# A change to a kernel

A Trainium2 kernel in raw Bass. Each change is traced through the code before it is run; then its result is given, and at the end why.

## The inputs

From the reference program:

~~~python
kernel_name = 'mk_decoder_postln_d2_seqx_r4_8d17c4'
~~~

The reference program's inputs, by name, type and shape:

~~~text
x: float32 [8, 256, 256]
ctx_768: float32 [8, 256, 192]
mask_BxS_bf1: bool [8, 256]
mask_BxS2_bf1: bool [8, 256]
L0_attn_in_proj_w: float32 [1024, 256]
L0_attn_conv_w: float32 [512, 1, 4]
L0_attn_conv_b: float32 [512]
L0_attn_x_proj_w: float32 [33, 512]
L0_attn_dt_proj_w: float32 [512, 1]
L0_attn_dt_proj_b: float32 [512]
L0_attn_A_log: float32 [512, 16]
L0_attn_D: float32 [512]
L0_attn_out_proj_w: float32 [256, 512]
L0_xattn_Wq: float32 [256, 512]
L0_xattn_Wk: float32 [192, 512]
L0_xattn_Wv: float32 [192, 512]
L0_xattn_Wo: float32 [512, 256]
L0_xattn_bo: float32 [256]
L0_ffn_gate_w: float32 [16, 256]
L0_ffn_w1: float32 [16, 256, 1024]
L0_ffn_w2: float32 [16, 1024, 256]
L1_attn_ln1_scale: float32 [256]
L1_attn_ln1_bias: float32 [256]
L1_attn_wq: float32 [256, 16, 16]
L1_attn_wk: float32 [256, 16, 16]
L1_attn_wv: float32 [256, 16, 16]
L1_attn_wo: float32 [16, 16, 256]
L1_attn_ln2_scale: float32 [256]
L1_attn_ln2_bias: float32 [256]
L1_attn_w1: float32 [256, 1024]
L1_attn_b1: float32 [1024]
L1_attn_w2: float32 [1024, 256]
L1_attn_b2: float32 [256]
L1_xattn_Wq: float32 [256, 128]
L1_xattn_Wk: float32 [192, 128]
L1_xattn_Wv: float32 [192, 256]
L1_xattn_W_film_in: float32 [256, 512]
L1_xattn_b_film_in: float32 [512]
L1_xattn_W_film_out: float32 [256, 512]
L1_xattn_b_film_out: float32 [512]
L1_xattn_g_norm_in: float32 [256]
L1_xattn_b_norm_in: float32 [256]
L1_xattn_g_norm_out: float32 [256]
L1_xattn_b_norm_out: float32 [256]
L1_xattn_g_ffn: float32 [256]
L1_xattn_b_ffn: float32 [256]
L1_xattn_W1: float32 [256, 1024]
L1_xattn_b1: float32 [1024]
L1_xattn_W2: float32 [1024, 256]
L1_xattn_b2: float32 [256]
L1_xattn_log_dt: float32 [256]
L1_xattn_A_re: float32 [256, 64]
L1_xattn_A_im: float32 [256, 64]
L1_xattn_C_re: float32 [256, 64]
L1_xattn_C_im: float32 [256, 64]
L1_xattn_D_skip: float32 [256]
L1_xattn_mod_gate: float32 []
L1_ffn_w_q: float32 [256, 2048]
L1_ffn_bn_gamma: float32 [2048]
L1_ffn_bn_beta: float32 [2048]
L1_ffn_keys: float32 [8, 64, 2, 128]
L1_ffn_down_embed: float32 [4096, 256]
L1_ffn_up_embed: float32 [4096, 256]
~~~

## The kernel

This version passes the check below. Parts that the changes do not touch are left out, as marked.

~~~python
from contextlib import ExitStack, contextmanager
import numpy as np
import concourse.bass as bass
from concourse import mybir
P = 128
B, S, D = 8, 256, 256
T = B * S
NT = T // P
KD = D // P
G4 = 512
F32 = mybir.dt.float32
BF16 = mybir.dt.bfloat16
# ... lines 13 to 2186 left out
def finish_gram(nc, name, X, Z, XT, ident, XC, GS, residual, affine, needs):
    LATE = 4
    with Stage(nc, name) as st:
# ... lines 2190 to 2204 left out
        stats2_ready = st.sem("stats2_ready")
        std2_ready = st.sem("std2_ready")
        normed2 = st.sem("normed2")
        turned = st.sem("turned")
        turned_read = st.sem("turned_read")
        row_ready = st.sem("row_ready")
        row_copied = st.sem("row_copied")
        ones_ready = st.sem("ones_ready")
        centered = st.sem("centered")
        gram_ready = st.sem("gram_ready")
        dve_chain = st.sem("dve_chain")
        pool_chain = st.sem("pool_chain")
        with st.block() as block:
            @block.tensor
            def _(pe):
                def turn(t):
                    pe.wait_ge(normed2, t + 1)
                    if t >= 2:
                        pe.wait_ge(turned_read, t - 1)
                    for k in range(KD):
                        ins = pe.transpose(TP[:, t % 2, k * P:(k + 1) * P], X[:, t, k * P:(k + 1) * P], ident[:, 0:P])
                    ins.then_inc(turned, 1)
                    if t == 0:
                        pe.matmul(RP[:, 0:D], ident[:, ONES:ONES + P], X[:, 0, :], start=True, stop=True)
                        for k in range(KD):
                            ins = pe.matmul(RC[:, k:k + 1], X[:, 0, k * P:(k + 1) * P], ident[:, ONES:ONES + 1], start=True, stop=True)
                        ins.then_inc(row_ready, 1)
                def gram(t):
                    if t == 0:
                        pe.wait_ge(ones_ready, 1)
                    pe.wait_ge(centered, t + 1)
                    for m in range(KD):
                        ins = pe.matmul(GP[:, m, 0:GW_], XC[:, t, m * P:(m + 1) * P], XC[:, t, 0:GW_], start=(t == 0), stop=(t == NT - 1))
                    return ins
                needs.wait(pe)
                for t in range(NT + LATE + 1):
                    if t < NT:
                        if t >= 2:
                            pe.wait_ge(residual_read, t - 1)
                        residual(pe, t, R[:, t % 2, 0:D]).then_inc(residual_ready, 1)
                    if 0 <= t - LATE < NT:
                        turn(t - LATE)
                    if t > LATE:
                        ins = gram(t - LATE - 1)
                ins.then_inc(gram_ready, 1)
            @block.vector
            def _(v):
                ch = Chain(v, dve_chain)
                def total(t):
                    v.wait_ge(residual_ready, t + 1)
                    v.tensor_tensor(Z[:, t, :], R[:, t % 2, 0:D], Z[:, t, :], ALU.add).then_inc(residual_read, 1)
                    v.wait_ge(residual_read, t + 1)
                    ch.link(v.bn_stats(raw[:, 0, t % 2, :], Z[:, t, :]))
                    v.bn_aggr(MV[:, 0, t, :], raw[:, 0, t % 2, :]).then_inc(stats_ready, 1)
                def norm(t):
                    v.wait_ge(stats_ready, t + 1)
                    v.wait_ge(std_ready, t + 1)
                    ch.link(v.reciprocal(RS[:, 0, t:t + 1], RS[:, 0, t:t + 1]))
                    v.tensor_scalar(Z[:, t, :], Z[:, t, :], MV[:, 0, t, 0:1], RS[:, 0, t:t + 1], ALU.subtract, ALU.mult).then_inc(normed, 1)
                def join(t):
                    v.wait_ge(affine_done, t + 1)
                    ch.link(v.tensor_tensor(X[:, t, :], X[:, t, :], Z[:, t, :], ALU.add))
                    ch.link(v.bn_stats(raw[:, 1, t % 2, :], X[:, t, :]))
                    v.bn_aggr(MV[:, 1, t, :], raw[:, 1, t % 2, :]).then_inc(stats2_ready, 1)
                def norm2(t):
                    v.wait_ge(stats2_ready, t + 1)
                    v.wait_ge(std2_ready, t + 1)
                    ch.link(v.reciprocal(RS[:, 1, t:t + 1], RS[:, 1, t:t + 1]))
                    v.tensor_scalar(X[:, t, :], X[:, t, :], MV[:, 1, t, 0:1], RS[:, 1, t:t + 1], ALU.subtract, ALU.mult).then_inc(normed2, 1)
                for t in range(NT + 2):
                    if t < NT:
                        total(t)
                    if 0 <= t - 2 < NT:
                        norm2(t - 2)
                    if t < NT:
                        norm(t)
                    if 0 <= t - 1 < NT:
                        join(t - 1)
            @block.gpsimd
            def _(pool):
                ch = Chain(pool, pool_chain)
                needs.wait(pool)
                pool.memset(XC[:, :, D:GW_], 1.0).then_inc(ones_ready, 1)
                for t in range(NT + 2):
                    if t < NT:
                        pool.wait_ge(normed, t + 1)
                        ch.link(pool.tensor_tensor(Z[:, t, :], Z[:, t, :], affine[:, 0, :], ALU.mult))
                        pool.tensor_tensor(Z[:, t, :], Z[:, t, :], affine[:, 1, :], ALU.add).then_inc(affine_done, 1)
                    u = t - 2
                    if u >= 0:
                        if u == 0:
                            pool.wait_ge(row_copied, 1)
                        pool.wait_ge(normed2, u + 1)
# ... lines 2298 to 2311 stand in the diff
                                       ACT.Copy).then_inc(turned_read, 1)
                        if u == 0:
                            act.wait_ge(row_ready, 1)
                            act.activation(ROW[:], RP[:, 0:D], ACT.Copy, scale=1.0 / P).then_inc(row_copied, 1)
                act.activation(GS[:, :, D + 1], RC[:, 0:KD], ACT.Copy, scale=1.0 / P)
                act.wait_ge(gram_ready, 1)
                for m in range(KD):
                    act.activation(GS[:, m, 0:D + 1], GP[:, m, 0:D + 1], ACT.Copy, scale=1.0 / T)
def peer_sides(nc, XT, ident, SV, IV, expert_loads, inputs):
    CG = 4
    NGR = NC_ // CG
    TU = 2
    UN = NT // TU
    BANKS = 3
    CK = CG * NK
    ACCUMULATE_TO, SCALE_AT, FOLD_AT, TURN_AT, SPLIT_AT = CG, CG, 5, 6, 6
    with Stage(nc, "sides") as st:
        WQ, WQT, KEYS, BN, SPLIT, GS = inputs.WQ, inputs.WQT, inputs.KEYS, inputs.BN, inputs.SPLIT, inputs.GS
        JUNK = st.sb("JUNK", [P, 2, D])
        VAR = st.sb("VAR", [P, NC_])
        QM = st.sb("QM", [P, NC_, 2])
        SD = st.sb("SD", [P, NC_])
        MEAN = st.sb("MEAN", [P, NC_])
        SCALE = st.sb("SCALE", [P, NC_])
        SHIFT = st.sb("SHIFT", [P, NC_])
        T3 = st.sb("T3", [P, NC_, 3])
        KS = st.sb("KS", [P, 2, CG, NK])
        WT_ = st.sb("WT", [P, 2, CG // 2, D])
        WP = st.sb("WP", [P, KD, NC_ * NK])
        B0 = st.sb("B0", [P, CK])
        BX = st.sb("BX", [P, CK])
        BH = st.sb("BH", [P, 2, CK], BF16)
        BR = st.sb("BR", [P, NC_ * NK], BF16)
        ONE16 = st.sb("ONE16", [P, P], BF16)
        I32_ = st.sb("I32", [P, 2, TU, CG, PK], U32)
        AT = st.ps("AT", [P, 2, 512])
        WTP = st.ps("WTP", [P, CG // 2, D])
        TP = st.ps("TP", [P, KD, CK])
        BP = st.ps("BP", [P, 512])
        SP_ = st.ps("SP_", [P, BANKS, TU, CK])
        at_ready = st.sem("at_ready")
        at_read = st.sem("at_read")
        var_ready = st.sem("var_ready")
        std_ready = st.sem("std_ready")
        affine_ready = st.sem("affine_ready")
        shift_ready = st.sem("shift_ready")
        keys_scaled = st.sem("keys_scaled")
        bias_ready = st.sem("bias_ready")
        bias_copied = st.sem("bias_copied")
        rest_ready = st.sem("rest_ready")
        rest_copied = st.sem("rest_copied")
        bias_split = st.sem("bias_split")
        folded = st.sem("folded")
        folded_copied = st.sem("folded_copied")
        turned = st.sem("turned")
        turned_copied = st.sem("turned_copied")
        ones_ready = st.sem("ones_ready")
        sims_ready = st.sem("sims_ready")
        sims_read = st.sem("sims_read")
        index_kept = st.sem("index_kept")
        dve_chain = st.sem("dve_chain")
        def cs(g):
            return slice(g * CG, (g + 1) * CG)
        with st.block() as block:
            @block.sync
            def _(sp):
                expert_loads.issue(sp)
            @block.tensor
            def _(pe):
                def spread(c):
                    if c >= 2:
                        pe.wait_ge(at_read, c - 1)
                    for k in range(KD):
                        ins = pe.matmul(AT[:, c % 2, 0:GW_], WQ[:, k, c * P:(c + 1) * P], GS[:, k, :], start=(k == 0), stop=(k == KD - 1))
                    ins.then_inc(at_ready, 1)
                def fold(g):
                    pe.wait_ge(shift_ready, g + 1)
                    if g:
                        pe.wait_ge(bias_copied, g)
                    for i in range(CG):
# ... lines 2392 to 2895 left out
~~~

## The check

Each version is built for the chip and then run in the instruction-level simulator with its race detector on. The run must end, and the outputs must be finite and agree with the reference within bounds. A version can fail by a data race, a semaphore race, a deadlock, NaN or inf, wrong values, a read of memory that it has not written, or a refusal by the build. The simulator fills memory that was never written with NaN and refuses most reads of bytes that still belong to an earlier tile. The race detector takes semaphore waits and drains, with what follows from them, as order. Queue order serves between TensorE's matmuls and transposes, except in the row-tile case below; on another engine it does not order a compute instruction's write after an earlier compute instruction's read, whatever the distance. It also counts as data races, when nothing orders them, two engines on one PSUM bank and 32-partition quadrant, reads included; two matmuls from different row tiles of one tiling mode into one bank and quadrant; and two Pool instructions in which different Q7 cores both read or both write the same 16 partitions, the cores being counted from each operand's start partition. A wait on an engine's compute instruction covers its earlier compute instructions. Most reads of SBUF or PSUM bytes last written under another tensor's name are refused, padding included.

## Change 1, to the kernel above

~~~diff
--- before.py
+++ after.py
@@ -2298,14 +2298,14 @@
                         pool.tensor_tensor(XC[:, u, 0:D], X[:, u, :], ROW[:], ALU.subtract).then_inc(centered, 1)
             @block.scalar
             def _(act):
-                for t in range(NT + 3):
+                for t in range(NT + 4):
                     if t < NT:
                         act.wait_ge(stats_ready, t + 1)
                         act.activation(RS[:, 0, t:t + 1], MV[:, 0, t, 1:2], ACT.Sqrt, bias=ident[:, EPS5:EPS5 + 1]).then_inc(std_ready, 1)
                     if 0 <= t - 1 < NT:
                         act.wait_ge(stats2_ready, t)
                         act.activation(RS[:, 1, t - 1:t], MV[:, 1, t - 1, 1:2], ACT.Sqrt, bias=ident[:, EPS5:EPS5 + 1]).then_inc(std2_ready, 1)
-                    u = t - 3
+                    u = t - 4
                     if u >= 0:
                         act.wait_ge(turned, u + 1)
                         act.activation(XT[:, :, u * P:(u + 1) * P], TP[:, u % 2, 0:D].rearrange("p (k n) -> p k n", k=KD),
~~~

### Trace

1. The diff has two hunk lines, both in the ScalarE program of `finish_gram`.
 - `for t in range(NT + 4)` replaces `NT + 3`, giving one more trip (NT = 2048/128 = 16, so t = 0..19).
 - `u = t - 4` replaces `u = t - 3`. The wait on `turned`, the copy of TP into XT with `turned_read`, and the u == 0 block (`row_ready`, RP to ROW, `row_copied`) all move one trip later. No buffer, shape or semaphore is added.

2. Does the trip count still cover every tile? The last trip is t = 19, so u = 15, and the first is t = 4, so u = 0. That makes sixteen copies, and the slice `u * P:(u + 1) * P` ends at 2048. The guards `t < NT` and `0 <= t - 1 < NT` keep the two Sqrt parts at sixteen each. The count closes.

3. Does reuse of the two TP slots still hold? `turn(w)` waits `turned_read` >= w - 1, which is the copy of u = w - 2, now in ScalarE trip w + 2. PE runs `turn(w)` in its trip w + 4, after `residual(w + 2)` in its trip w + 2. For w = 6, ScalarE trip 8 first needs `stats_ready` 9, that is residual(8), which PE issues in trip 8, before turn(6) in trip 10. The copy u = 4 needs turn(4), in PE trip 8. No cycle comes through TP, and both directions keep their waits.

4. The other thing that moved is `row_copied`. Its only printed increment is in `if u == 0:` on ScalarE, now at t = 4. Its reader is Pool: `u = t - 2`, `if u == 0: pool.wait_ge(row_copied, 1)`, reached at Pool t = 2. Can ScalarE reach t = 4's tail while Pool stands at t = 2?

5. Pool by hand.
 - t = 0: `normed` >= 1, the affine pair, `affine_done` = 1.
 - t = 1: `affine_done` = 2.
 - t = 2: `normed` >= 3, `affine_done` = 3, then u = 0 and a wait for `row_copied` >= 1.
 Pool's t = 3, which would raise `affine_done` to 4, lies behind this wait in Pool's stream.

6. ScalarE by hand.
 - t = 0: `stats_ready` 1, `std_ready` 1. The second Sqrt is skipped.
 - t = 1: `stats_ready` 2, `stats2_ready` 1 gives `std2_ready` 1.
 - t = 2: `stats_ready` 3, `stats2_ready` 2.
 - t = 3: `stats_ready` 4, `stats2_ready` 3. u = -1, so nothing more.
 - t = 4: `stats_ready` 5, `std_ready` 5, then `act.wait_ge(stats2_ready, t)` with t = 4. Only after this come `turned` 1, the copy, `row_ready` and `row_copied`.

7. VectorE by hand. Its trip is total(t), norm2(t - 2), norm(t), join(t - 1).
 - Trip 3: total(3); norm2(1) with `std2_ready` 2; norm(3) with `std_ready` 4; join(2) with `affine_done` >= 3. Pool gave 3 before it blocked, so `stats2_ready` = 3.
 - Trip 4: total(4) needs residual(4), and PE's wait there is `residual_read` >= 3, already met. norm2(2) needs `std2_ready` 3, from ScalarE t = 3. norm(4) needs `std_ready` 5, from ScalarE t = 4's first part. join(3) then waits `affine_done` >= 4.
 `stats2_ready` = 4 comes only from join(3).

8. The cycle is then ScalarE t = 4 waits `stats2_ready` 4; VectorE join(3) waits `affine_done` 4; Pool must pass t = 2 to give that; Pool waits `row_copied` 1; ScalarE gives it only after its wait for `stats2_ready` 4. Can PE break it? PE trip 4 runs turn(0) with `normed2` 1 and raises `row_ready`, but PE never increments `row_copied`, `affine_done` or `stats2_ready`. PE then issues residual(5) and stops in gram(0) at `centered` >= 1, which Pool also holds back.

9. Check against the old distance, where u = 0 fell at t = 3. ScalarE needed only `stats2_ready` 3, which is join(2) with `affine_done` 3, and Pool gives that before its `row_copied` wait. So the old order had exactly zero slack on this path and one trip of delay closes the loop. The reasoning agrees with the passing version.

10. Does some other fault come first? The prefix up to the stop keeps every wait, and no ScalarE access moves earlier; TP, RP and ROW are not yet read. Left-out lines 2190 to 2204 precede the printed part of the semaphore list and the blocks; the increments that matter are printed inside the blocks. The Trainium skill lists an unsatisfiable set of semaphore waits as a usual cause of a kernel-level hang.

11. Weighing: TP slots and counts are sound. The four-way wait in step 8 is met on every schedule, as each engine's semaphore waits stand in its own instruction stream. The forecast is a deadlock in `finish_gram`, with tile 0's centring never started.

Verdict before the run: it deadlocks (chance of passing: 2 in 100).

### Result

The version deadlocked.

~~~text
DeadlockException: Deadlock detected!
simulate(): machine quiescent with 58 timeline(s) still parked — deadlock:
  core 0 I-15867: parked on SemWait { wait: SyncWait { sync_type: semaphore, id: 176, ant_name: Some("s4end_centered"), wait_mode: sem_ge_imm, wait_value: Some(1), wait_reg: None }, receive_overhead_ns: 29 }
  core 0 I-16151: parked on SemWait { wait: SyncWait { sync_type: semaphore, id: 167, ant_name: Some("s4end_affine_done"), wait_mode: sem_ge_imm, wait_value: Some(4), wait_reg: None }, receive_overhead_ns: 7 }
[cut]
~~~

## Trying a fix

Step 8 found this cycle: `s4end_centered` at 1 is PE in gram(0), `s4end_affine_done` at 4 is VectorE in join(3); the Pool and ScalarE lines are likely cut. `u = t - 4` delayed `row_copied` too. Returning only the ROW copy to trip 3 supplies it.

~~~diff
--- before.py
+++ after.py
@@ -2306,4 +2306,7 @@
                         act.wait_ge(stats2_ready, t)
                         act.activation(RS[:, 1, t - 1:t], MV[:, 1, t - 1, 1:2], ACT.Sqrt, bias=ident[:, EPS5:EPS5 + 1]).then_inc(std2_ready, 1)
+                    if t == 3:
+                        act.wait_ge(row_ready, 1)
+                        act.activation(ROW[:], RP[:, 0:D], ACT.Copy, scale=1.0 / P).then_inc(row_copied, 1)
                     u = t - 4
                     if u >= 0:
@@ -2311,7 +2314,4 @@
                         act.activation(XT[:, :, u * P:(u + 1) * P], TP[:, u % 2, 0:D].rearrange("p (k n) -> p k n", k=KD),
                                        ACT.Copy).then_inc(turned_read, 1)
-                        if u == 0:
-                            act.wait_ge(row_ready, 1)
-                            act.activation(ROW[:], RP[:, 0:D], ACT.Copy, scale=1.0 / P).then_inc(row_copied, 1)
                 act.activation(GS[:, :, D + 1], RC[:, 0:KD], ACT.Copy, scale=1.0 / P)
                 act.wait_ge(gram_ready, 1)
~~~

ScalarE now raises `row_copied` after `stats2_ready` 3, which needs only `affine_done` 3, so Pool can leave trip 2 and release join(3). PE reaches `row_ready` in trip 4 without a copy of tile 0. The XT copies stay one trip later, sixteen in all; turn(w) still waits for copy w - 2 in ScalarE trip w + 2. Every PSUM read keeps its wait, so only a fault in left-out lines remains as a risk. Chance of passing: 95 in 100.

The patched version passed the check.

The run confirms that returning the ROW copy to ScalarE's trip 3 cures the deadlock; the patched version was not run on a chip. No wait is added. The ROW copy now stands ahead of the first XT copy, which it followed in the original, and the XT copies keep their later trip. What is given up is the ROW part of the change, so the path to `row_copied` has zero slack again. Moving Pool's wait for it, together with the subtraction that reads ROW, one trip later is another place, untested here.

## Why change 1 failed

The rule comes from the code: each engine's program meets its waits in order, so an increment behind a wait cannot happen until that wait is met. Before the change, the one-time increment stood in ScalarE's trip 3, ahead of the wait for `stats2_ready` 4 that Pool's next trip had to feed through `join(3)`; the change put it behind that wait. A chip, not run, would hang too: the Trainium skill's hang page names unsatisfiable semaphore waits as a cause.

The trace in hindsight. The forecast was right. Step 8 decided it, built on the counts in steps 5 to 7, and its side claim that TensorE stops in `gram(0)` is confirmed by the message. Step 9 holds: the passing patched version relies on the same order in trip 3. Step 11's "four-way wait" is miscounted: the ring in step 8 has three waits, on ScalarE, VectorE and Pool, while TensorE is held up by it. No deciding step rested on left-out lines, and the runs showed no second fault.

To carry over. When an increment such as `row_copied` is moved later in one engine's program, list every wait now ahead of it. Follow each through the other engines to see whether it needs an increment standing behind the wait for the moved one.
